# A change to a kernel

A Trainium2 kernel in raw Bass for eight cores. Each change is traced through the code before it is run; then its result is given, and at the end why.

## The inputs

The reference program's inputs, by name, type and shape, before any split over the cores:

~~~text
x: float32 [16, 512, 512]
ctx_1024: float32 [16, 512, 512]
g_xattn: float32 [1]
g_ffn: float32 [1]
L0_ffn_w1: float32 [2048, 512]
L0_ffn_b1: float32 [2048]
L0_ffn_w2: float32 [512, 2048]
L0_ffn_b2: float32 [512]
~~~

## The kernel

This version passes the check below. Parts that the changes do not touch are left out, as marked.

~~~python
from contextlib import ExitStack
import numpy as np
import concourse.bass as bass
from concourse import mybir
ALU = mybir.AluOpType
ACT = mybir.ActivationFunctionType
F32 = mybir.dt.float32
F32R = mybir.dt.float32r
F16 = mybir.dt.float16
F8 = mybir.dt.float8e4
CORES = 8
P = 128
HEADS = 16
LOCAL = 128
NEG = -1e9
EPS = 1e-5
BLK = 4
DC = 4
GRP = 4
GROUPS = HEADS // GRP
PAIRS = HEADS // 2
HALF = 2
BIG = 3.0e38
ROWS = 3 * (512 // HEADS)
QUERIES = 3
K_DIRECT, Q_DIRECT = 2, 1
PROBS = 2
PE_SUMS = 10
W1_STAGES = 4
W2_PIECES = 16
EXP_LAG = 2
NMAX_LAG = GRP
NMAXT_LAG = GRP + 3
ROWS_LAG = GRP + 3
ST_LAG = 9
EXPT_LAG = ST_LAG + 1
SELECT_LAG = EXPT_LAG + GRP - 1
PV_LAG = ST_LAG + 6
LAST_PV = HEADS - GRP + PV_LAG + 2
OUT_COPY_AT = LAST_PV + 1
OUT_AT = LAST_PV + 3
ATTN_AT = OUT_AT
# ... lines 43 to 45 left out
XT_AT = NORM2_AT + 1
QT_AT = -20
STATS1_AT, NORM1_AT, Q_HI_AT, Q_LO_AT = QT_AT - 8, QT_AT - 5, QT_AT - 4, QT_AT - 2
KT_AT = -24
K_HI_AT, K_LO_AT = KT_AT - 6, KT_AT - 5
FFN_AT = HEADS * (HALF - 1) + XT_AT + 4
FFN1_RATE, FFN2_RATE = 8, 4
WARM_UP = {K_HI_AT: 7, QT_AT + 1: 3} | {t: 2 for t in range(11)}
W1_AT, W1_STEP = 1, 4
W2_AT, W2_STEP = FFN_AT - 8, 2
BULK_AT = 16
def window(qb):
    lo, hi = max(0, qb - 1), min(BLK - 1, qb + 1)
    return lo, hi - lo + 1, (lo - qb + 1) * P
def key_due(t, at, blocks):
    return [n for n in range(blocks) if t == at + (2 if n == 1 else HEADS * n)]
def query_due(t, at, blocks):
    return [n for n in range(blocks) if t == at + HEADS * n + (7 if n == 1 else 0)]
def head(t, lag, blocks):
    s = t - lag
    return [(s // HEADS, s % HEADS, s)] if 0 <= s < HEADS * blocks else []
def unit(t, lag, blocks):
    return [(n, h // GRP, s // GRP) for n, h, s in head(t, lag, blocks) if h % GRP == 0]
def flamingo_block(nc, x, ctx_in, g_xattn, g_ffn, w1t, b1t, w2t, b2, picks, out):
    NB, N, D = x.shape
    FT = w1t.shape[0]
    F = FT * P
    DH = D // HEADS
    SCALE = float(DH) ** -0.5
    BLOCKS = NB * BLK
    HALVES = BLOCKS // HALF
    FFN1_SLOTS = FT * 3 * DC // FFN1_RATE
    FFN2_SLOTS = FT // FFN2_RATE
    FFN_SLOTS = FFN1_SLOTS + HALF * FFN2_SLOTS
    assert N == BLK * P and D == DC * P and F == FT * P and FFN_SLOTS == HALF * HEADS
    def due(t, at):
        return [n for n in range(BLOCKS) if t == HEADS * n + at]
    def ffn1_done_at(s, f):
        return FFN_AT + FFN_SLOTS * s + (3 * DC * (f + 1) - 1) // FFN1_RATE
    def ffn2_done_at(n):
        return FFN_AT + FFN_SLOTS * (n // HALF) + FFN1_SLOTS + FFN2_SLOTS * (n % HALF + 1) - 1
    def sums_on_pe(u):
        return u < PE_SUMS
    def pe_groups(n):
        return min(GROUPS, max(0, PE_SUMS - GROUPS * n))
    def sums_due(t, at):
        return [n for n in range(BLOCKS) if pe_groups(n) and t == HEADS * n + GRP * (pe_groups(n) - 1) + at]
    def rsums(n):
        return sum(1 + (0 < pe_groups(i) < GROUPS) for i in range(n + 1))
    CLOCK = range(K_HI_AT, FFN_AT + FFN_SLOTS * HALVES + 4)
    with ExitStack() as stack:
        def sb(name, shape, dt):
            return stack.enter_context(nc.sbuf_tensor(name, shape, dt))
        def bank(name):
            return stack.enter_context(nc.psum_tensor(name, [P, 512], F32))
        def sem(name):
            return stack.enter_context(nc.semaphore(name))
        ctx_sb = [sb(f"ctx_sb{b}", [P, BLK, D], F32) for b in range(NB)]
        x1 = [sb(f"x1_{b}", [P, BLK, D], F32) for b in range(NB)]
        norm1 = sb("norm1", [P, D], F32)
        norm2 = sb("norm2", [P, 2, D], F32)
        q_split = sb("q_split", [P, 2, HEADS, 2, DH], F16)
        k_split = sb("k_split", [P, 2, HEADS, 2, DH], F16)
        queries = sb("queries", [P, QUERIES, HEADS, P], F16)
        keys = sb("keys", [P, BLK, HEADS, P], F16)
# ... lines 111 to 114 left out
        w2_q = sb("w2_q", [P, FT, D], F8)
        xt_hi = sb("xt_hi", [P, DC, 2, HALF, P], F32R)
        xt_lo = sb("xt_lo", [P, DC, 2, HALF, P], F32R)
        hq = sb("hq", [P, FT, 2, HALF * P], F8)
        masked = sb("masked", [P, 3, 3 * P], F32)
        probs_t = sb("probs_t", [P, PROBS, GRP, 3 * P], F32)
        nmax = sb("nmax", [P, 2, P - ROWS], F16)
        out_t = sb("out_t", [P, GROUPS * P], F32)
        sums_t = hq[:, 0:FT // 4].rearrange("p f s t -> p (f s t)").bitcast(F32)
        attn = sb("attn", [P, D], F32)
        y16 = sb("y16", [P, HALF, D], F16)
        y = sb("y", [P, HALF, D], F32)
        mask = sb("mask", [P, 3 * P], F32)
        ident = sb("ident", [P, P], F32)
        ident16 = sb("ident16", [P, P], F16)
        ones = sb("ones", [P, DH], F32)
        b1_sb = sb("b1_sb", [P, FT], F32)
        b2_q = sb("b2_q", [P, D], F16)
        gates = sb("gates", [P, 2], F32)
        tg = sb("tg", [P, 2], F32)
        nbias = sb("nbias", [P, BLOCKS * HEADS], F32)
        sums = sb("sums", [P, BLOCKS, HEADS], F32)
        rsum = sb("rsum", [P, HEADS], F32)
        stats1 = sb("stats1", [P, BLOCKS, 6], F32)
        aggr1 = sb("aggr1", [P, BLOCKS, 2], F32)
# ... lines 140 to 146 left out
        s_bank = [bank(f"s_bank{i}") for i in range(2)]
        t_bank = [bank(f"t_bank{i}") for i in range(2)]
        f_bank = [bank(f"f_bank{i}") for i in range(2)]
        o_bank = bank("o_bank")
        m_bank = bank("m_bank")
        consts_ready, small_in = sem("consts_ready"), sem("small_in")
        ones_ready, nmax_ready = sem("ones_ready"), sem("nmax_ready")
# ... lines 154 to 158 left out
        w2_landed = [sem(f"w2_landed{i}") for i in range(2)]
        w1_hi_done, w1_lo_done, w2_done = sem("w1_hi_done"), sem("w1_lo_done"), sem("w2_done")
# ... lines 161 to 163 left out
        q_hi_done, q_lo_done = sem("q_hi_done"), sem("q_lo_done")
# ... lines 165 to 167 left out
        q_packed, k_packed = sem("q_packed"), sem("k_packed")
        q_rows = [sem(f"q_rows{i}") for i in range(QUERIES)]
        k_rows = [sem(f"k_rows{i}") for i in range(BLK)]
        scores_done, max_done, exp_done = sem("scores_done"), sem("max_done"), sem("exp_done")
        nmax_hi_done, nmax_done = sem("nmax_hi_done"), sem("nmax_done")
        nmaxT_done, nmax_rows = sem("nmaxT_done"), sem("nmax_rows")
        st_done, expt_done, sel_done, pv_done = sem("st_done"), sem("expt_done"), sem("sel_done"), sem("pv_done")
        sums_copied, sums_picked, rsum_done = sem("sums_copied"), sem("sums_picked"), sem("rsum_done")
        out_copied, outT_done, attn_done, x1_done = sem("out_copied"), sem("outT_done"), sem("attn_done"), sem("x1_done")
# ... lines 177 to 184 left out
        def x1_of(n):
            return x1[n // BLK][:, n % BLK, :]
        def ctx_of(n):
            return ctx_sb[n // BLK][:, n % BLK, :]
        def by_head(rows):
            return rows.rearrange("p (h d) -> p h d", h=HEADS)
        def place(h):
            return h % 2 * PAIRS + h // 2
        def group_of(block, g):
            return block.rearrange("p (o e) t -> p o e t", o=2)[:, :, g * GRP // 2:(g + 1) * GRP // 2, :]
        def nmax_broadcast():
            rows = m_bank[ROWS:P, :].bitcast(F16)[:, 0:P]
            return rows.unsqueeze(1).unsqueeze(1).broadcast_to([P - ROWS, 2, GRP // 2, P])
        def k_rows_of(n):
            return 16 * sum(1 if i < K_DIRECT else 4 for i in range(n % BLK, n + 1, BLK))
        def q_rows_of(n):
            return 16 * sum(1 if i < Q_DIRECT else 4 for i in range(n % QUERIES, n + 1, QUERIES))
        def xt_of(xt, n):
            return xt[:, :, n // HALF % 2, n % HALF, :]
        selects = []
        for u in range(BLOCKS * GROUPS):
            qb = u // GROUPS % BLK
            selects += [(u, 0, True)] if qb > 0 else []
            selects += [(u, (window(qb)[1] - 1) * P, False)] if qb < BLK - 1 else []
        def last_select(u):
            return sum(1 for v, _, _ in selects if v <= u)
        def w1_tile(f):
            return slice(None), slice(None), slice(f * P, (f + 1) * P)
        def w1_stage(f):
            i = f % W1_STAGES
            quarter = FT // 4
            buffer = (hq[:, (i + 1) * quarter:(i + 2) * quarter].rearrange("p f s t -> p (f s t)") if i < 3
                      else y16[:].rearrange("p t d -> p (t d)"))
            return buffer.bitcast(F32).rearrange("p (c o) -> p c o", c=DC)
        def w2_stage(k):
            return y[:, k % 2, :]
# ... lines 221 to 229 left out
        def split_bank(kind, n):
            return {("kT", 0): o_bank, ("kT", 1): f_bank[0], ("qT", 0): m_bank}.get((kind, n), m_bank)[:].bitcast(F16)
# ... lines 232 to 291 left out
        def _(pool):
# ... lines 293 to 307 left out
            for t in CLOCK:
# ... lines 309 to 318 left out
                for n, g, u in unit(t, SELECT_LAG, BLOCKS):
                    pool.wait_ge(expt_done, GRP * (u + 1))
                    for v, col, before in selects:
                        if v == u:
                            corner = probs_t[:, u % PROBS, :, col:col + P]
                            nc.gpsimd.affine_select(out=corner, in_=corner, compare_op=ALU.is_ge, fill=0.0, base=0,
                                                    pattern=[[0, GRP], [-1 if before else 1, P]],
                                                    channel_multiplier=1 if before else -1).then_inc(sel_done, 1)
                for f in range(FT):
                    for part in range(2):
                        if t == W1_AT + W1_STEP * f + 1 + part:
                            pool.wait_ge(w1_hi_done, f + 1)
                            rows = slice(part * DC // 2, (part + 1) * DC // 2)
                            nc.gpsimd.tensor_tensor(w1_lo[w1_tile(f)][:, rows], w1_stage(f)[:, rows],
                                                    w1_hi[w1_tile(f)][:, rows].bitcast(F32), ALU.subtract
                                                    ).then_inc(w1_lo_done, 1)
        @block.scalar
        def _(act):
            for t in CLOCK:
                for s in range(HALVES):
                    for f in range(FT):
                        if t == ffn1_done_at(s, f) + 1:
                            act.wait_ge(ffn1_done, s * FT + f + 1)
                            if s * FT + f == 0:
                                act.wait_ge(sums_picked, -(-PE_SUMS // GROUPS))
                            if s * FT + f == FT // 4:
                                act.wait_ge(w1_lo_done, 2 * FT)
                            nc.scalar.activation(hq[:, f, s % 2, :], f_bank[(f + 1) % 2][:, 0:HALF * P], ACT.Relu,
                                                 bias=b1_sb[:, f:f + 1], saturate=False).then_inc(hq_done, 1)
                if t == 2:
                    act.wait_ge(small_in, 64)
                    nc.scalar.activation(tg[:], gates[:], ACT.Tanh).then_inc(gates_ready, 1)
                for n, h, m in head(t, EXPT_LAG, BLOCKS):
                    u, width = m // GRP, window(n % BLK)[1]
                    act.wait_ge(st_done, m + 1)
                    if h % GRP == 0 and u >= PROBS:
                        act.wait_ge(pv_done, u - PROBS + 1)
                    nc.scalar.activation(probs_t[:, u % PROBS, h % GRP, 0:width * P],
                                         t_bank[m % 2][:, 0:width * P], ACT.Exp, scale=SCALE).then_inc(expt_done, 1)
                for n in sums_due(t, PV_LAG + 3):
                    cols = pe_groups(n) * P
                    act.wait_ge(pv_done, GROUPS * n + pe_groups(n))
                    if n > 0:
                        act.wait_ge(sums_picked, n)
                    nc.scalar.activation(sums_t[:, 0:cols], f_bank[n % 2][:, 0:cols], ACT.Copy).then_inc(sums_copied, 1)
                for n, h, m in head(t, EXP_LAG, BLOCKS):
                    if not sums_on_pe(m // GRP):
                        act.wait_ge(max_done, m + 1)
                        scaled = masked[:, m % 3, 0:window(n % BLK)[1] * P]
                        nc.scalar.activation(scaled, scaled, ACT.Exp, bias=nbias[:, m:m + 1], scale=-1.0,
                                             accum_out=sums[:, n, h:h + 1]).then_inc(exp_done, 1)
                for f in range(FT):
                    if t == W1_AT + W1_STEP * f:
                        act.wait_ge(w1_landed[f % W1_STAGES], 16 * (f // W1_STAGES + 1))
                        nc.scalar.activation(w1_hi[w1_tile(f)], w1_stage(f), ACT.Copy).then_inc(w1_hi_done, 1)
                for n, g, u in unit(t, ROWS_LAG, BLOCKS):
                    if sums_on_pe(u):
                        act.wait_ge(nmaxT_done, u + 1)
                        nc.scalar.activation(
                            group_of(queries[ROWS:P, n % QUERIES], g), nmax_broadcast(), ACT.Copy).then_inc(nmax_rows, 1)
                for n in query_due(t, Q_HI_AT, BLOCKS):
                    act.wait_ge(norm1_done, n + 1)
                    if n >= 2:
                        act.wait_ge(qT_done, n - 1)
                    nc.scalar.activation(q_split[:, n % 2, :, 0, :], by_head(norm1[:]), ACT.Copy).then_inc(q_hi_done, 1)
                for n in due(t, XT_AT):
                    act.wait_ge(xT_done, n + 1)
# ... lines 386 to 405 left out
        def _(dve):
            for t in CLOCK:
# ... lines 408 to 464 left out
                for n in range(BLOCKS):
                    if t == ffn2_done_at(n) + 1:
                        dve.wait_ge(ffn2_done, n + 1)
                        dve.wait_ge(b2_ready, 1)
                        if n >= HALF:
                            dve.wait_ge(y_done, n - HALF + 1)
                        nc.vector.tensor_tensor(y16[:, n % HALF, :], f_bank[(n + 1) % HALF][:], b2_q[:], ALU.add).then_inc(y16_done, 1)
                for n, g, u in unit(t, ROWS_LAG, BLOCKS):
                    if not sums_on_pe(u):
                        dve.wait_ge(nmaxT_done, u + 1)
                        nc.vector.tensor_copy(
                            group_of(queries[ROWS:P, n % QUERIES], g), nmax_broadcast()).then_inc(nmax_rows, 1)
                for n, g, u in unit(t, NMAX_LAG, BLOCKS):
                    dve.wait_ge(max_done, GRP * (u + 1))
                    if u == 0:
                        dve.wait_ge(nmax_ready, 1)
                    if u >= 2:
                        dve.wait_ge(nmaxT_done, u - 1)
                    nc.vector.tensor_scalar(nmax[:, u % 2, 0:GRP], nbias[:, GRP * u:GRP * (u + 1)], 1 / SCALE, None, ALU.mult
                                            ).then_inc(nmax_done if sums_on_pe(u) else nmax_hi_done, 1)
                for n, h, m in head(t, 0, BLOCKS):
                    _, width, col = window(n % BLK)
                    dve.wait_ge(scores_done, m + 1)
                    if m - 3 >= PE_SUMS * GRP:
                        dve.wait_ge(exp_done, m - 3 - PE_SUMS * GRP + 1)
                    nc.vector.tensor_tensor_reduce(masked[:, m % 3, 0:width * P], s_bank[m % 2][:, 0:width * P],
                                                   mask[:, col:col + width * P], -SCALE, BIG, ALU.add, ALU.min,
                                                   accum_out=nbias[:, m:m + 1]).then_inc(max_done, 1)
                for n in sums_due(t, PV_LAG + 4):
                    heads = pe_groups(n) * GRP
                    if n > 0:
                        dve.wait_ge(attn_done, n)
                    dve.wait_ge(sums_picked, n + 1)
                    nc.vector.reciprocal(rsum[:, 0:heads], f_bank[n % 2][:, 0:heads]).then_inc(rsum_done, 1)
                for n in due(t, ATTN_AT):
                    if n > 0:
                        dve.wait_ge(attn_done, n)
                    heads = pe_groups(n) * GRP
                    if heads < HEADS:
                        dve.wait_ge(exp_done, HEADS * (n + 1) - GRP * PE_SUMS)
                        nc.vector.reciprocal(rsum[:, heads:], sums[:, n, heads:]).then_inc(rsum_done, 1)
                    dve.wait_ge(rsum_done, rsums(n))
                    dve.wait_ge(outT_done, n + 1)
                    if n > 0:
                        dve.wait_ge(x1_done, n)
                    nc.vector.tensor_tensor(by_head(attn[:]), by_head(m_bank[:]),
                                            rsum[:].unsqueeze(2).broadcast_to([P, HEADS, DH]), ALU.mult).then_inc(attn_done, 1)
                for n in due(t, X1_AT):
                    dve.wait_ge(attn_done, n + 1)
# ... lines 514 to 537 left out
                for n in query_due(t, NORM1_AT, BLOCKS):
                    dve.wait_ge(rstd1_done, n + 1)
                    if n > 0:
                        dve.wait_ge(q_lo_done, n)
                    nc.vector.tensor_scalar(norm1[:], x1_of(n), aggr1[:, n, 0:1],
                                            rstd1[:, n:n + 1], ALU.subtract, ALU.mult).then_inc(norm1_done, 1)
                for n, g, u in unit(t, NMAX_LAG, BLOCKS):
                    if not sums_on_pe(u):
                        dve.wait_ge(nmax_hi_done, u - PE_SUMS + 1)
                        nc.vector.scalar_tensor_tensor(out=nmax[:, u % 2, GRP:2 * GRP], in0=nbias[:, GRP * u:GRP * (u + 1)],
                                                       scalar=1 / SCALE, in1=nmax[:, u % 2, 0:GRP], op0=ALU.mult,
                                                       op1=ALU.subtract).then_inc(nmax_done, 1)
                for k in range(W2_PIECES):
                    if t == W2_AT + W2_STEP * k:
                        dve.wait_ge(w2_landed[k % 2], 16 * (k // 2 + 1))
                        nc.vector.tensor_copy(w2_q[:, k, :], w2_stage(k), saturate=False).then_inc(w2_done, 1)
                for n in query_due(t, Q_LO_AT, BLOCKS):
                    dve.wait_ge(q_hi_done, n + 1)
                    nc.vector.tensor_tensor(q_split[:, n % 2, :, 1, :], by_head(norm1[:]),
                                            q_split[:, n % 2, :, 0, :], ALU.subtract).then_inc(q_lo_done, 1)
        @block.tensor
        def _(pe):
            pe.wait_ge(consts_ready, 6)
# ... lines 561 to 576 left out
            def transpose_pairs(to, split):
                for pair in range(PAIRS):
                    last = nc.tensor.transpose(to[:, pair * P:(pair + 1) * P],
                                               split[:, 2 * pair:2 * pair + 2].rearrange("p h a d -> p (h a d)"), ident16[:])
                return last
            def m_bank_jobs(t, place):
                for i, (at, when, kind, n) in enumerate(jobs):
                    if (at, when) != (t, place):
                        continue
                    wait_m_bank(i)
                    if kind == "kT":
                        pe.wait_ge(k_lo_done, n + 1)
                        transpose_pairs(split_bank(kind, n), k_split[:, n % 2]).then_inc(kT_done, 1)
                    elif kind == "qT":
                        pe.wait_ge(q_lo_done, n + 1)
                        transpose_pairs(split_bank(kind, n), q_split[:, n % 2]).then_inc(qT_done, 1)
                    elif kind == "nmaxT":
                        pe.wait_ge(nmax_done, n + 1)
                        nc.tensor.transpose(m_bank[ROWS:P, :].bitcast(F16)[:, 0:P], nmax[:, n % 2, :],
                                            ident16[:]).then_inc(nmaxT_done, 1)
                    else:
                        if kind == "out":
                            pe.wait_ge(out_copied, n + 1)
                        else:
                            pe.wait_ge(norm2_done, n + 1)
                        src = out_t[:] if kind == "out" else norm2[:, n % 2, :]
                        for c in range(DC):
                            last = nc.tensor.transpose(m_bank[:, c * P:(c + 1) * P], src[:, c * P:(c + 1) * P], ident[:])
                        last.then_inc(outT_done if kind == "out" else xT_done, 1)
            def ffn(t, part):
                s, n = divmod(t - FFN_AT, FFN_SLOTS)
                if not 0 <= s < HALVES:
                    return
                if n < FFN1_SLOTS:
                    for k in range(part * FFN1_RATE // 2, (part + 1) * FFN1_RATE // 2):
                        f, i = divmod(n * FFN1_RATE + k, 3 * DC)
                        if i == 0:
                            if f == 0:
                                pe.wait_ge(xt_lo_done, HALF * (s + 1))
                            if s == 0:
                                pe.wait_ge(w1_lo_done, 2 * (f + 1))
                            if f >= 2:
                                pe.wait_ge(hq_done, s * FT + f - 1)
                            elif s > 0:
                                pe.wait_ge(y16_done, HALF * (s - 1) + f + 1)
                            elif f == 1:
                                pe.wait_ge(rsum_done, rsums((PE_SUMS - 1) // GROUPS - 1) + 1)
                        w, xt = ((w1_hi, xt_hi), (w1_hi, xt_lo), (w1_lo, xt_hi))[i // DC]
                        last = nc.tensor.matmul(f_bank[(f + 1) % 2][:, 0:HALF * P], w[:, i % DC, f * P:(f + 1) * P],
                                                xt[:, i % DC, s % 2].rearrange("p t c -> p (t c)"),
                                                start=(i == 0), stop=(i == 3 * DC - 1))
                        if i == 3 * DC - 1:
                            last.then_inc(ffn1_done, 1)
                else:
                    tb, n = divmod(n - FFN1_SLOTS, FFN2_SLOTS)
                    for k in range(part * FFN2_RATE // 2, (part + 1) * FFN2_RATE // 2):
                        f = n * FFN2_RATE + k
                        if f == 0 and tb == 0:
                            if s == 0:
                                pe.wait_ge(w2_done, W2_PIECES)
                            pe.wait_ge(hq_done, s * FT + FT - 1)
                        if f == FT - FFN2_RATE and tb == 0:
                            pe.wait_ge(hq_done, (s + 1) * FT)
                        last = nc.tensor.matmul(f_bank[(tb + 1) % 2][:], hq[:, f, s % 2, tb * P:(tb + 1) * P], w2_q[:, f, :],
                                                start=(f == 0), stop=(f == FT - 1))
                    if f == FT - 1:
                        last.then_inc(ffn2_done, 1)
            for t in CLOCK:
                m_bank_jobs(t, 0)
                for n, h, m in head(t, ST_LAG, BLOCKS):
                    lo, width, _ = window(n % BLK)
                    if h == 0 and n < BLK:
                        for kb in range(0 if n == 0 else n + 1, lo + width):
                            pe.wait_ge(picks_landed[kb], 16)
                    if h % GRP == 0:
                        pe.wait_ge(nmax_rows, m // GRP + 1)
                    if m >= 2:
                        pe.wait_ge(expt_done, m - 1)
                    for j in range(width):
                        last = nc.tensor.matmul(t_bank[m % 2][:, j * P:(j + 1) * P], keys[:, lo + j, place(h), :],
                                                queries[:, n % QUERIES, place(h), :], start=True, stop=True)
                    last.then_inc(st_done, 1)
                for _ in range(WARM_UP.get(t, 0)):
                    nc.tensor.matmul(f_bank[1][:, 0:P], ident[:], ident[:], start=True, stop=True)
                for n, h, m in head(t, 0, BLOCKS):
                    b, qb = divmod(n, BLK)
                    lo, width, _ = window(qb)
                    if h == 0:
                        pe.wait_ge(q_rows[n % QUERIES], q_rows_of(n))
                        for kb in range(0 if qb == 0 else qb + 1, lo + width):
                            pe.wait_ge(k_rows[kb], k_rows_of(b * BLK + kb))
                    if m >= 2:
                        pe.wait_ge(max_done, m - 1)
                    nc.tensor.matmul(s_bank[m % 2][:, 0:width * P], queries[0:ROWS, n % QUERIES, place(h), :],
                                     keys[0:ROWS, lo:lo + width, place(h), :], start=True, stop=True).then_inc(scores_done, 1)
                ffn(t, 0)
                m_bank_jobs(t, 1)
                ffn(t, 1)
                m_bank_jobs(t, 2)
                for n in sums_due(t, PV_LAG + 4):
                    pe.wait_ge(sums_copied, n + 1)
                    for g in range(pe_groups(n)):
                        last = nc.tensor.matmul(f_bank[n % 2][:, g * GRP:(g + 1) * GRP], sums_t[:, g * P:(g + 1) * P],
                                                ident[:, 0:P:DH], start=True, stop=True)
                    last.then_inc(sums_picked, 1)
                m_bank_jobs(t, 3)
                for n, h, m in head(t, PV_LAG, BLOCKS):
                    (lo, width, _), (g, step), u = window(n % BLK), divmod(h, GRP), m // GRP
# ... lines 685 to 688 left out
                    if step > 0:
                        pe.wait_ge(sel_done, last_select(u) - width + 1 + step)
                    else:
                        pe.wait_ge(expt_done, GRP * (u + 1))
                        if u == 0:
                            pe.wait_ge(ones_ready, 1)
                        if g == 0 and n > 0:
                            pe.wait_ge(out_copied, n)
                        if g == 0 and sums_on_pe(u) and n >= 2:
                            pe.wait_ge(rsum_done, rsums(n - 2))
                    for dst in (o_bank, f_bank[n % 2]) if sums_on_pe(u) else (o_bank,):
                        for h4 in range(GRP):
                            at = (g * GRP + h4) * DH
                            values = ctx_sb[n // BLK][:, lo + j, at:at + DH] if dst is o_bank else ones[:]
                            last = nc.tensor.matmul(dst[h4 * DH:(h4 + 1) * DH, g * P:(g + 1) * P], values,
                                                    probs_t[:, u % PROBS, h4, j * P:(j + 1) * P],
                                                    start=(step == 0), stop=(step == width - 1))
                    if step == width - 1:
                        last.then_inc(pv_done, 1)
def kernel(**inputs):
    import concourse.bacc as bacc
# ... lines 710 to 713 left out
    hidden, width = w1.shape
# ... lines 715 to 727 left out
    for name, a in arrays.items():
        shape = (per_core,) + a.shape[1:] if name in own else a.shape
        args.append(nc.dram_tensor(f"in_{name}", shape, mybir.dt.from_np(a.dtype), kind="ExternalInput").ap())
    args.append(nc.dram_tensor("out_y", (per_core,) + arrays["x"].shape[1:], F32, kind="ExternalOutput").ap())
# ... lines 732 to 739 left out
~~~

## The check

Each version is built for the chip and then run in the instruction-level simulator with its race detector on. The run must end, and the outputs must be finite and agree with the reference within bounds. A version can fail by a data race, a semaphore race, a deadlock, NaN or inf, wrong values, a read of memory that it has not written, or a refusal by the build. The simulator fills memory that was never written with NaN and refuses most reads of bytes that still belong to an earlier tile. The race detector takes semaphore waits and drains, with what follows from them, as order. Queue order serves between TensorE's matmuls and transposes, except in the row-tile case below; on another engine it does not order a compute instruction's write after an earlier compute instruction's read, whatever the distance. It also counts as data races, when nothing orders them, two engines on one PSUM bank and 32-partition quadrant, reads included; two matmuls from different row tiles of one tiling mode into one bank and quadrant; and two Pool instructions in which different Q7 cores both read or both write the same 16 partitions, the cores being counted from each operand's start partition. A wait on an engine's compute instruction covers its earlier compute instructions. Most reads of SBUF or PSUM bytes last written under another tensor's name are refused, padding included.

## Change 1, to the kernel above

~~~diff
--- before.py
+++ after.py
@@ -25,17 +25,18 @@
 QUERIES = 3
 K_DIRECT, Q_DIRECT = 2, 1
 PROBS = 2
-PE_SUMS = 10
+PE_FULL = 12
 W1_STAGES = 4
 W2_PIECES = 16
-EXP_LAG = 2
-NMAX_LAG = GRP
-NMAXT_LAG = GRP + 3
-ROWS_LAG = GRP + 3
-ST_LAG = 9
+NMAXT_LAG = GRP + 1
+ROWS_LAG = GRP + 1
+ST_LAG = 7
 EXPT_LAG = ST_LAG + 1
 SELECT_LAG = EXPT_LAG + GRP - 1
 PV_LAG = ST_LAG + 6
+ONES_LAG = PV_LAG + 2
+PICK_AT = HEADS - GRP + ONES_LAG + 2
+SPARE = 3 * P
 LAST_PV = HEADS - GRP + PV_LAG + 2
 OUT_COPY_AT = LAST_PV + 1
 OUT_AT = LAST_PV + 3
@@ -48,11 +49,11 @@
 STATS1_AT, NORM1_AT, Q_HI_AT, Q_LO_AT = QT_AT - 8, QT_AT - 5, QT_AT - 4, QT_AT - 2
 KT_AT = -24
 K_HI_AT, K_LO_AT = KT_AT - 6, KT_AT - 5
-FFN_AT = HEADS * (HALF - 1) + XT_AT + 4
+FFN_AT = HEADS * (HALF - 1) + XT_AT + 2
 FFN1_RATE, FFN2_RATE = 8, 4
 WARM_UP = {K_HI_AT: 7, QT_AT + 1: 3} | {t: 2 for t in range(11)}
 W1_AT, W1_STEP = 1, 4
-W2_AT, W2_STEP = FFN_AT - 8, 2
+W2_AT, W2_STEP = FFN_AT - 10, 2
 BULK_AT = 16
 def window(qb):
     lo, hi = max(0, qb - 1), min(BLK - 1, qb + 1)
@@ -84,14 +85,10 @@
         return FFN_AT + FFN_SLOTS * s + (3 * DC * (f + 1) - 1) // FFN1_RATE
     def ffn2_done_at(n):
         return FFN_AT + FFN_SLOTS * (n // HALF) + FFN1_SLOTS + FFN2_SLOTS * (n % HALF + 1) - 1
-    def sums_on_pe(u):
-        return u < PE_SUMS
-    def pe_groups(n):
-        return min(GROUPS, max(0, PE_SUMS - GROUPS * n))
-    def sums_due(t, at):
-        return [n for n in range(BLOCKS) if pe_groups(n) and t == HEADS * n + GRP * (pe_groups(n) - 1) + at]
-    def rsums(n):
-        return sum(1 + (0 < pe_groups(i) < GROUPS) for i in range(n + 1))
+    def ones_due(t):
+        return [u for n, g, u in unit(t, ONES_LAG, BLOCKS)]
+    T_TILES = [t for t in range(FFN_AT + FFN_SLOTS * HALVES) if head(t, ST_LAG, BLOCKS) or ones_due(t)]
+    S_TILES = [t for t in range(FFN_AT + FFN_SLOTS * HALVES) if head(t, 0, BLOCKS) or due(t, PICK_AT)]
     CLOCK = range(K_HI_AT, FFN_AT + FFN_SLOTS * HALVES + 4)
     with ExitStack() as stack:
         def sb(name, shape, dt):
@@ -116,11 +113,12 @@
         xt_hi = sb("xt_hi", [P, DC, 2, HALF, P], F32R)
         xt_lo = sb("xt_lo", [P, DC, 2, HALF, P], F32R)
         hq = sb("hq", [P, FT, 2, HALF * P], F8)
-        masked = sb("masked", [P, 3, 3 * P], F32)
+        masked = sb("masked", [P, 2, 3 * P], mybir.dt.bfloat16)
+        psum_t = sb("psum_t", [P, 2, GRP, P], F32)
         probs_t = sb("probs_t", [P, PROBS, GRP, 3 * P], F32)
         nmax = sb("nmax", [P, 2, P - ROWS], F16)
         out_t = sb("out_t", [P, GROUPS * P], F32)
-        sums_t = hq[:, 0:FT // 4].rearrange("p f s t -> p (f s t)").bitcast(F32)
+        sums_t = sb("sums_t", [P, GROUPS * P], F32)
         attn = sb("attn", [P, D], F32)
         y16 = sb("y16", [P, HALF, D], F16)
         y = sb("y", [P, HALF, D], F32)
@@ -132,8 +130,6 @@
         b2_q = sb("b2_q", [P, D], F16)
         gates = sb("gates", [P, 2], F32)
         tg = sb("tg", [P, 2], F32)
-        nbias = sb("nbias", [P, BLOCKS * HEADS], F32)
-        sums = sb("sums", [P, BLOCKS, HEADS], F32)
         rsum = sb("rsum", [P, HEADS], F32)
         stats1 = sb("stats1", [P, BLOCKS, 6], F32)
         aggr1 = sb("aggr1", [P, BLOCKS, 2], F32)
@@ -168,8 +164,8 @@
         q_packed, k_packed = sem("q_packed"), sem("k_packed")
         q_rows = [sem(f"q_rows{i}") for i in range(QUERIES)]
         k_rows = [sem(f"k_rows{i}") for i in range(BLK)]
-        scores_done, max_done, exp_done = sem("scores_done"), sem("max_done"), sem("exp_done")
-        nmax_hi_done, nmax_done = sem("nmax_hi_done"), sem("nmax_done")
+        scores_done, max_done = sem("scores_done"), sem("max_done")
+        padd_done, psum_done, sums_done = sem("padd_done"), sem("psum_done"), sem("sums_done")
         nmaxT_done, nmax_rows = sem("nmaxT_done"), sem("nmax_rows")
         st_done, expt_done, sel_done, pv_done = sem("st_done"), sem("expt_done"), sem("sel_done"), sem("pv_done")
         sums_copied, sums_picked, rsum_done = sem("sums_copied"), sem("sums_picked"), sem("rsum_done")
@@ -208,6 +204,10 @@
             selects += [(u, (window(qb)[1] - 1) * P, False)] if qb < BLK - 1 else []
         def last_select(u):
             return sum(1 for v, _, _ in selects if v <= u)
+        def width_of(u):
+            return window(u // GROUPS % BLK)[1]
+        def wide_before(u):
+            return sum(1 for v in range(PE_FULL, u) if width_of(v) == 3)
         def w1_tile(f):
             return slice(None), slice(None), slice(f * P, (f + 1) * P)
         def w1_stage(f):
@@ -324,6 +324,27 @@
                             nc.gpsimd.affine_select(out=corner, in_=corner, compare_op=ALU.is_ge, fill=0.0, base=0,
                                                     pattern=[[0, GRP], [-1 if before else 1, P]],
                                                     channel_multiplier=1 if before else -1).then_inc(sel_done, 1)
+                    if u >= PE_FULL:
+                        pool.wait_ge(sel_done, last_select(u))
+                        if u - 2 >= PE_FULL:
+                            pool.wait_ge(sums_done, u - 1)
+                        part = [probs_t[:, u % PROBS, :, j * P:(j + 1) * P] for j in range(width_of(u))]
+                        total = psum_t[:, u % 2]
+                        if width_of(u) == 3:
+                            nc.gpsimd.tensor_tensor(total, part[0], part[1], ALU.add).then_inc(padd_done, 1)
+                            pool.wait_ge(padd_done, wide_before(u) + 1)
+                            nc.gpsimd.tensor_tensor(total, total, part[2], ALU.add).then_inc(psum_done, 1)
+                        else:
+                            nc.gpsimd.tensor_tensor(total, part[0], part[1], ALU.add).then_inc(psum_done, 1)
+                for n in query_due(t, Q_LO_AT, BLOCKS):
+                    if n >= 2:
+                        pool.wait_ge(q_hi_done, n + 1)
+                        nc.gpsimd.tensor_tensor(q_split[:, n % 2, :, 1, :], by_head(norm1[:]),
+                                                q_split[:, n % 2, :, 0, :], ALU.subtract).then_inc(q_lo_done, 1)
+                for k in range(W2_PIECES):
+                    if t == W2_AT + W2_STEP * k:
+                        pool.wait_ge(w2_landed[k % 2], 16 * (k // 2 + 1))
+                        nc.gpsimd.tensor_copy(w2_q[:, k, :], w2_stage(k), saturate=False).then_inc(w2_done, 1)
                 for f in range(FT):
                     for part in range(2):
                         if t == W1_AT + W1_STEP * f + 1 + part:
@@ -339,43 +360,42 @@
                     for f in range(FT):
                         if t == ffn1_done_at(s, f) + 1:
                             act.wait_ge(ffn1_done, s * FT + f + 1)
-                            if s * FT + f == 0:
-                                act.wait_ge(sums_picked, -(-PE_SUMS // GROUPS))
-                            if s * FT + f == FT // 4:
-                                act.wait_ge(w1_lo_done, 2 * FT)
+                            if s == 0 and f in (FT // 4, FT // 2, 3 * FT // 4):
+                                act.wait_ge(w1_lo_done, 2 * (FT - W1_STAGES + 4 * f // FT))
                             nc.scalar.activation(hq[:, f, s % 2, :], f_bank[(f + 1) % 2][:, 0:HALF * P], ACT.Relu,
                                                  bias=b1_sb[:, f:f + 1], saturate=False).then_inc(hq_done, 1)
                 if t == 2:
                     act.wait_ge(small_in, 64)
                     nc.scalar.activation(tg[:], gates[:], ACT.Tanh).then_inc(gates_ready, 1)
-                for n, h, m in head(t, EXPT_LAG, BLOCKS):
-                    u, width = m // GRP, window(n % BLK)[1]
-                    act.wait_ge(st_done, m + 1)
-                    if h % GRP == 0 and u >= PROBS:
-                        act.wait_ge(pv_done, u - PROBS + 1)
-                    nc.scalar.activation(probs_t[:, u % PROBS, h % GRP, 0:width * P],
-                                         t_bank[m % 2][:, 0:width * P], ACT.Exp, scale=SCALE).then_inc(expt_done, 1)
-                for n in sums_due(t, PV_LAG + 3):
-                    cols = pe_groups(n) * P
-                    act.wait_ge(pv_done, GROUPS * n + pe_groups(n))
-                    if n > 0:
-                        act.wait_ge(sums_picked, n)
-                    nc.scalar.activation(sums_t[:, 0:cols], f_bank[n % 2][:, 0:cols], ACT.Copy).then_inc(sums_copied, 1)
-                for n, h, m in head(t, EXP_LAG, BLOCKS):
-                    if not sums_on_pe(m // GRP):
-                        act.wait_ge(max_done, m + 1)
-                        scaled = masked[:, m % 3, 0:window(n % BLK)[1] * P]
-                        nc.scalar.activation(scaled, scaled, ACT.Exp, bias=nbias[:, m:m + 1], scale=-1.0,
-                                             accum_out=sums[:, n, h:h + 1]).then_inc(exp_done, 1)
+                if t - 1 in T_TILES:
+                    tile = t_bank[T_TILES.index(t - 1) % 2]
+                    for u in ones_due(t - 1):
+                        act.wait_ge(sums_done, u + 1)
+                        for n, h, m in head(t - 1, ST_LAG, BLOCKS):
+                            act.wait_ge(st_done, m + 1)
+                        if u % GROUPS == 0 and u > 0:
+                            act.wait_ge(sums_picked, u // GROUPS)
+                        nc.scalar.activation(sums_t[:, u % GROUPS * P:(u % GROUPS + 1) * P], tile[:, SPARE:SPARE + P],
+                                             ACT.Copy).then_inc(sums_copied, 1)
+                    for n, h, m in head(t - 1, ST_LAG, BLOCKS):
+                        u, width = m // GRP, window(n % BLK)[1]
+                        act.wait_ge(st_done, m + 1)
+                        if h % GRP == 0 and u >= PROBS:
+                            act.wait_ge(pv_done, u - PROBS + 1)
+                            if u - PROBS < PE_FULL:
+                                act.wait_ge(sums_done, u - PROBS + 1)
+                            else:
+                                act.wait_ge(psum_done, u - PROBS - PE_FULL + 1)
+                        nc.scalar.activation(probs_t[:, u % PROBS, h % GRP, 0:width * P], tile[:, 0:width * P],
+                                             ACT.Exp, scale=SCALE).then_inc(expt_done, 1)
                 for f in range(FT):
                     if t == W1_AT + W1_STEP * f:
                         act.wait_ge(w1_landed[f % W1_STAGES], 16 * (f // W1_STAGES + 1))
                         nc.scalar.activation(w1_hi[w1_tile(f)], w1_stage(f), ACT.Copy).then_inc(w1_hi_done, 1)
                 for n, g, u in unit(t, ROWS_LAG, BLOCKS):
-                    if sums_on_pe(u):
-                        act.wait_ge(nmaxT_done, u + 1)
-                        nc.scalar.activation(
-                            group_of(queries[ROWS:P, n % QUERIES], g), nmax_broadcast(), ACT.Copy).then_inc(nmax_rows, 1)
+                    act.wait_ge(nmaxT_done, u + 1)
+                    nc.scalar.activation(
+                        group_of(queries[ROWS:P, n % QUERIES], g), nmax_broadcast(), ACT.Copy).then_inc(nmax_rows, 1)
                 for n in query_due(t, Q_HI_AT, BLOCKS):
                     act.wait_ge(norm1_done, n + 1)
                     if n >= 2:
@@ -469,41 +489,26 @@
                         if n >= HALF:
                             dve.wait_ge(y_done, n - HALF + 1)
                         nc.vector.tensor_tensor(y16[:, n % HALF, :], f_bank[(n + 1) % HALF][:], b2_q[:], ALU.add).then_inc(y16_done, 1)
-                for n, g, u in unit(t, ROWS_LAG, BLOCKS):
-                    if not sums_on_pe(u):
-                        dve.wait_ge(nmaxT_done, u + 1)
-                        nc.vector.tensor_copy(
-                            group_of(queries[ROWS:P, n % QUERIES], g), nmax_broadcast()).then_inc(nmax_rows, 1)
-                for n, g, u in unit(t, NMAX_LAG, BLOCKS):
-                    dve.wait_ge(max_done, GRP * (u + 1))
-                    if u == 0:
-                        dve.wait_ge(nmax_ready, 1)
-                    if u >= 2:
-                        dve.wait_ge(nmaxT_done, u - 1)
-                    nc.vector.tensor_scalar(nmax[:, u % 2, 0:GRP], nbias[:, GRP * u:GRP * (u + 1)], 1 / SCALE, None, ALU.mult
-                                            ).then_inc(nmax_done if sums_on_pe(u) else nmax_hi_done, 1)
-                for n, h, m in head(t, 0, BLOCKS):
-                    _, width, col = window(n % BLK)
-                    dve.wait_ge(scores_done, m + 1)
-                    if m - 3 >= PE_SUMS * GRP:
-                        dve.wait_ge(exp_done, m - 3 - PE_SUMS * GRP + 1)
-                    nc.vector.tensor_tensor_reduce(masked[:, m % 3, 0:width * P], s_bank[m % 2][:, 0:width * P],
-                                                   mask[:, col:col + width * P], -SCALE, BIG, ALU.add, ALU.min,
-                                                   accum_out=nbias[:, m:m + 1]).then_inc(max_done, 1)
-                for n in sums_due(t, PV_LAG + 4):
-                    heads = pe_groups(n) * GRP
-                    if n > 0:
-                        dve.wait_ge(attn_done, n)
-                    dve.wait_ge(sums_picked, n + 1)
-                    nc.vector.reciprocal(rsum[:, 0:heads], f_bank[n % 2][:, 0:heads]).then_inc(rsum_done, 1)
+                if t in S_TILES:
+                    tile = s_bank[S_TILES.index(t) % 2]
+                    for n, h, m in head(t, 0, BLOCKS):
+                        _, width, col = window(n % BLK)
+                        u = m // GRP
+                        dve.wait_ge(scores_done, m + 1)
+                        if m == 0:
+                            dve.wait_ge(nmax_ready, 1)
+                        if h % GRP == 0 and u >= 2:
+                            dve.wait_ge(nmaxT_done, u - 1)
+                        nc.vector.tensor_tensor_reduce(masked[:, m % 2, 0:width * P], tile[:, 0:width * P],
+                                                       mask[:, col:col + width * P], -1.0, BIG, ALU.add, ALU.min,
+                                                       accum_out=nmax[:, u % 2, h % GRP:h % GRP + 1]).then_inc(max_done, 1)
+                    for n in due(t, PICK_AT):
+                        dve.wait_ge(sums_picked, n + 1)
+                        if n > 0:
+                            dve.wait_ge(attn_done, n)
+                        nc.vector.reciprocal(rsum[:], tile[:, SPARE:SPARE + HEADS]).then_inc(rsum_done, 1)
                 for n in due(t, ATTN_AT):
-                    if n > 0:
-                        dve.wait_ge(attn_done, n)
-                    heads = pe_groups(n) * GRP
-                    if heads < HEADS:
-                        dve.wait_ge(exp_done, HEADS * (n + 1) - GRP * PE_SUMS)
-                        nc.vector.reciprocal(rsum[:, heads:], sums[:, n, heads:]).then_inc(rsum_done, 1)
-                    dve.wait_ge(rsum_done, rsums(n))
+                    dve.wait_ge(rsum_done, n + 1)
                     dve.wait_ge(outT_done, n + 1)
                     if n > 0:
                         dve.wait_ge(x1_done, n)
@@ -541,20 +546,11 @@
                         dve.wait_ge(q_lo_done, n)
                     nc.vector.tensor_scalar(norm1[:], x1_of(n), aggr1[:, n, 0:1],
                                             rstd1[:, n:n + 1], ALU.subtract, ALU.mult).then_inc(norm1_done, 1)
-                for n, g, u in unit(t, NMAX_LAG, BLOCKS):
-                    if not sums_on_pe(u):
-                        dve.wait_ge(nmax_hi_done, u - PE_SUMS + 1)
-                        nc.vector.scalar_tensor_tensor(out=nmax[:, u % 2, GRP:2 * GRP], in0=nbias[:, GRP * u:GRP * (u + 1)],
-                                                       scalar=1 / SCALE, in1=nmax[:, u % 2, 0:GRP], op0=ALU.mult,
-                                                       op1=ALU.subtract).then_inc(nmax_done, 1)
-                for k in range(W2_PIECES):
-                    if t == W2_AT + W2_STEP * k:
-                        dve.wait_ge(w2_landed[k % 2], 16 * (k // 2 + 1))
-                        nc.vector.tensor_copy(w2_q[:, k, :], w2_stage(k), saturate=False).then_inc(w2_done, 1)
                 for n in query_due(t, Q_LO_AT, BLOCKS):
-                    dve.wait_ge(q_hi_done, n + 1)
-                    nc.vector.tensor_tensor(q_split[:, n % 2, :, 1, :], by_head(norm1[:]),
-                                            q_split[:, n % 2, :, 0, :], ALU.subtract).then_inc(q_lo_done, 1)
+                    if n < 2:
+                        dve.wait_ge(q_hi_done, n + 1)
+                        nc.vector.tensor_tensor(q_split[:, n % 2, :, 1, :], by_head(norm1[:]),
+                                                q_split[:, n % 2, :, 0, :], ALU.subtract).then_inc(q_lo_done, 1)
         @block.tensor
         def _(pe):
             pe.wait_ge(consts_ready, 6)
@@ -591,7 +587,7 @@
                         pe.wait_ge(q_lo_done, n + 1)
                         transpose_pairs(split_bank(kind, n), q_split[:, n % 2]).then_inc(qT_done, 1)
                     elif kind == "nmaxT":
-                        pe.wait_ge(nmax_done, n + 1)
+                        pe.wait_ge(max_done, GRP * (n + 1))
                         nc.tensor.transpose(m_bank[ROWS:P, :].bitcast(F16)[:, 0:P], nmax[:, n % 2, :],
                                             ident16[:]).then_inc(nmaxT_done, 1)
                     else:
@@ -619,8 +615,6 @@
                                 pe.wait_ge(hq_done, s * FT + f - 1)
                             elif s > 0:
                                 pe.wait_ge(y16_done, HALF * (s - 1) + f + 1)
-                            elif f == 1:
-                                pe.wait_ge(rsum_done, rsums((PE_SUMS - 1) // GROUPS - 1) + 1)
                         w, xt = ((w1_hi, xt_hi), (w1_hi, xt_lo), (w1_lo, xt_hi))[i // DC]
                         last = nc.tensor.matmul(f_bank[(f + 1) % 2][:, 0:HALF * P], w[:, i % DC, f * P:(f + 1) * P],
                                                 xt[:, i % DC, s % 2].rearrange("p t c -> p (t c)"),
@@ -643,6 +637,29 @@
                         last.then_inc(ffn2_done, 1)
             for t in CLOCK:
                 m_bank_jobs(t, 0)
+                if t in T_TILES:
+                    k = T_TILES.index(t)
+                    tile = t_bank[k % 2]
+                    if k >= 2:
+                        for n, h, m in head(T_TILES[k - 2], ST_LAG, BLOCKS):
+                            pe.wait_ge(expt_done, m + 1)
+                        for u in ones_due(T_TILES[k - 2]):
+                            pe.wait_ge(sums_copied, u + 1)
+                    for u in ones_due(t):
+                        if u == 0:
+                            pe.wait_ge(ones_ready, 1)
+                        if u < PE_FULL:
+                            pe.wait_ge(expt_done, GRP * (u + 1))
+                            pe.wait_ge(sel_done, last_select(u))
+                            parts = [probs_t[:, u % PROBS, :, j * P:(j + 1) * P] for j in range(width_of(u))]
+                        else:
+                            pe.wait_ge(psum_done, u - PE_FULL + 1)
+                            parts = [psum_t[:, u % 2]]
+                        for j, part in enumerate(parts):
+                            for h4 in range(GRP):
+                                last = nc.tensor.matmul(tile[h4 * DH:(h4 + 1) * DH, SPARE:SPARE + P], ones[:], part[:, h4, :],
+                                                        start=(j == 0), stop=(j == len(parts) - 1))
+                        last.then_inc(sums_done, 1)
                 for n, h, m in head(t, ST_LAG, BLOCKS):
                     lo, width, _ = window(n % BLK)
                     if h == 0 and n < BLK:
@@ -650,14 +667,26 @@
                             pe.wait_ge(picks_landed[kb], 16)
                     if h % GRP == 0:
                         pe.wait_ge(nmax_rows, m // GRP + 1)
-                    if m >= 2:
-                        pe.wait_ge(expt_done, m - 1)
                     for j in range(width):
-                        last = nc.tensor.matmul(t_bank[m % 2][:, j * P:(j + 1) * P], keys[:, lo + j, place(h), :],
+                        last = nc.tensor.matmul(tile[:, j * P:(j + 1) * P], keys[:, lo + j, place(h), :],
                                                 queries[:, n % QUERIES, place(h), :], start=True, stop=True)
                     last.then_inc(st_done, 1)
                 for _ in range(WARM_UP.get(t, 0)):
                     nc.tensor.matmul(f_bank[1][:, 0:P], ident[:], ident[:], start=True, stop=True)
+                if t in S_TILES:
+                    k = S_TILES.index(t)
+                    tile = s_bank[k % 2]
+                    if k >= 2:
+                        for n, h, m in head(S_TILES[k - 2], 0, BLOCKS):
+                            pe.wait_ge(max_done, m + 1)
+                        for n in due(S_TILES[k - 2], PICK_AT):
+                            pe.wait_ge(rsum_done, n + 1)
+                    for n in due(t, PICK_AT):
+                        pe.wait_ge(sums_copied, GROUPS * (n + 1))
+                        for g in range(GROUPS):
+                            last = nc.tensor.matmul(tile[:, SPARE + g * GRP:SPARE + (g + 1) * GRP], sums_t[:, g * P:(g + 1) * P],
+                                                    ident[:, 0:P:DH], start=True, stop=True)
+                        last.then_inc(sums_picked, 1)
                 for n, h, m in head(t, 0, BLOCKS):
                     b, qb = divmod(n, BLK)
                     lo, width, _ = window(qb)
@@ -665,20 +694,12 @@
                         pe.wait_ge(q_rows[n % QUERIES], q_rows_of(n))
                         for kb in range(0 if qb == 0 else qb + 1, lo + width):
                             pe.wait_ge(k_rows[kb], k_rows_of(b * BLK + kb))
-                    if m >= 2:
-                        pe.wait_ge(max_done, m - 1)
-                    nc.tensor.matmul(s_bank[m % 2][:, 0:width * P], queries[0:ROWS, n % QUERIES, place(h), :],
+                    nc.tensor.matmul(tile[:, 0:width * P], queries[0:ROWS, n % QUERIES, place(h), :],
                                      keys[0:ROWS, lo:lo + width, place(h), :], start=True, stop=True).then_inc(scores_done, 1)
                 ffn(t, 0)
                 m_bank_jobs(t, 1)
                 ffn(t, 1)
                 m_bank_jobs(t, 2)
-                for n in sums_due(t, PV_LAG + 4):
-                    pe.wait_ge(sums_copied, n + 1)
-                    for g in range(pe_groups(n)):
-                        last = nc.tensor.matmul(f_bank[n % 2][:, g * GRP:(g + 1) * GRP], sums_t[:, g * P:(g + 1) * P],
-                                                ident[:, 0:P:DH], start=True, stop=True)
-                    last.then_inc(sums_picked, 1)
                 m_bank_jobs(t, 3)
                 for n, h, m in head(t, PV_LAG, BLOCKS):
                     (lo, width, _), (g, step), u = window(n % BLK), divmod(h, GRP), m // GRP
@@ -690,19 +711,14 @@
                         pe.wait_ge(sel_done, last_select(u) - width + 1 + step)
                     else:
                         pe.wait_ge(expt_done, GRP * (u + 1))
-                        if u == 0:
-                            pe.wait_ge(ones_ready, 1)
                         if g == 0 and n > 0:
                             pe.wait_ge(out_copied, n)
-                        if g == 0 and sums_on_pe(u) and n >= 2:
-                            pe.wait_ge(rsum_done, rsums(n - 2))
-                    for dst in (o_bank, f_bank[n % 2]) if sums_on_pe(u) else (o_bank,):
-                        for h4 in range(GRP):
-                            at = (g * GRP + h4) * DH
-                            values = ctx_sb[n // BLK][:, lo + j, at:at + DH] if dst is o_bank else ones[:]
-                            last = nc.tensor.matmul(dst[h4 * DH:(h4 + 1) * DH, g * P:(g + 1) * P], values,
-                                                    probs_t[:, u % PROBS, h4, j * P:(j + 1) * P],
-                                                    start=(step == 0), stop=(step == width - 1))
+                    for h4 in range(GRP):
+                        at = (g * GRP + h4) * DH
+                        last = nc.tensor.matmul(o_bank[h4 * DH:(h4 + 1) * DH, g * P:(g + 1) * P],
+                                                ctx_sb[n // BLK][:, lo + j, at:at + DH],
+                                                probs_t[:, u % PROBS, h4, j * P:(j + 1) * P],
+                                                start=(step == 0), stop=(step == width - 1))
                     if step == width - 1:
                         last.then_inc(pv_done, 1)
 def kernel(**inputs):
~~~

### Trace

1. Hunks in order.
 - Constants: `PE_FULL = 12`, `ST_LAG = 7`. This gives EXPT_LAG 8, SELECT_LAG 11, PV_LAG 13, ONES_LAG 15, PICK_AT 29, SPARE 384, LAST_PV 27, ATTN_AT 30. NMAXT_LAG and ROWS_LAG become 5.
 - `FFN_AT` and `W2_AT` each move by 2 against their anchors.
 - Helpers `T_TILES` and `S_TILES` number the bank uses.
 - SBUF: `masked` is bf16 with two slots; `psum_t` and a separate `sums_t` are new; `nbias` and `sums` go.
 - Semaphores: `padd_done`, `psum_done`, `sums_done` replace `exp_done`, `nmax_hi_done`, `nmax_done`.
 - Pool: adds for u >= 12, `q_lo` for n >= 2, the w2 casts.
 - ACT: three hq waits, sums copies from t_bank, all nmax rows.
 - DVE: the reduce writes `nmax` directly; the reciprocal reads s_bank.
 - PE: ones matmuls in t_bank columns 384:512, pick matmuls in s_bank from column 384; f_bank no longer takes sums.

2. Does the nmax arithmetic still hold? The old reduce gave min(-SCALE*(s+mask)), then multiplied by 1/SCALE. The new one uses scale -1.0, so it gives -max directly. F16 rounding shifts both numerator and denominator, since every sum now comes from `probs_t`. `masked` reaches about 5.7e9, which bf16 holds. Nothing reads it. The values agree.

3. Columns 4 to 31 of `nmax`: in the old kernel PE-sum units wrote only 0:GRP and the transpose read all 32. The first reduce still waits `nmax_ready`, now at m == 0. Slot reuse: at h%4 == 0, u >= 2 there is `dve.wait_ge(nmaxT_done, u - 1)`, which covers the transpose of u-2. The transpose waits `max_done, GRP * (n + 1)`. Ordered.

4. Is `accum_out` in F16 legal? The reduction is min, not a sum, and VectorE computes in fp32 internally per the Trainium skill's VectorE page. It does not say whether the builder restricts the dtype of this output. This stays an open build risk.

5. `masked` WAW: m writes slot m%2 after m-2. DVE waits `scores_done m+1`; PE issued that matmul after `max_done` for tile k-2. Tiles t = 0..16*BLOCKS-1 are consecutive, so that is m-2. Ordered.

6. s_bank sharing. At t = 29, k = 29, bank 1. PE waits max_done 28 (tile 27), then `sums_copied, 4`, writes columns 384:400, then writes scores to 0:width*128 <= 384. Both groups are single matmuls with start, so a later start clears only has_written bits; the PSUM page says data stays. DVE waits `scores_done 30` before any read, then `sums_picked 1`. PE returns to the bank at t = 31 after max_done 30 and rsum_done 1. With BLOCKS = 8 the last pick is t = 141, index 128, bank 0; tile 126 is awaited. No collision.

7. t_bank sharing. Unit u at t = 4u+15. For u = 0, t = 15, k = 8, bank 0: PE waits expt_done 7 for tile t = 13. Then come expt_done 4, selects, and ones matmuls into quadrants h4. j is outer, h4 inner, so each quadrant's start at j = 0 clears only its own zero region; j = 1 accumulates. The ST matmul follows with its own start after the groups have ended. ACT at t = 16 waits sums_done and st_done 9 before reading. PE at t = 17 waits expt_done 9 and `sums_copied, 1`. A unit-only tile (BLOCKS = 8: t = 135, 139) is handled by the same loops. Would `tile` be stale? The T block sets it before ST and the S block before scores. No.

8. `sums_t`: the copy of u = 4n waits `sums_picked, n` before overwriting slice 0. Pick waits 4(n+1) copies. ACT copies u = 3 at t = 28, pick is at 29. All sixteen columns of `rsum` are written; DVE waits `attn_done, n` first, and the attention multiply waits `rsum_done, n + 1`. The removed attn_done wait there is covered by `x1_done, n`, as X1 waits attn_done.

9. `probs_t` reuse. ACT for u waits pv_done u-1, and sums_done u-1 when u-2 < 12, else psum_done u-13. For u = 14: psum_done 1, the Pool add of unit 12. For u = 13: sums_done 12, unit 11. Readers are covered.

10. Pool adds. u = 12 (block 3, qb 3) has width 2: one add, psum_done 1. u = 16 is qb 0, width 2. u = 20, width 3: `wide_before(20)` is 0, so the wait is padd_done 1 before the in-place second add. `psum_t` reuse waits sums_done u-1, covering u-2. The adds wait `sel_done, last_select(u)`, which orders them after Pool's own selects in `probs_t`.

11. `q_lo` on two engines: can increments mix? Pool's n = 2 waits q_hi_done 3; ACT waited norm1_done 3; DVE's norm1 for n = 2 waited `q_lo_done, 2`. DVE's two increments precede Pool's. q_split reuse goes through ACT's `qT_done, n - 1`. norm1 rewriting waits q_lo_done. No semaphore race.

12. w2 casts: Pool waits w2_landed; PE waits `w2_done` 16 before ffn2. Later writes into y follow ffn2_done and so all casts. They end at FFN_AT+20, before ffn2 at FFN_AT+24. Operands are SBUF. The issuer of the w2 DMA is not printed.

13. hq as w1 staging. f = 4 waits 26, so tile 12's two parts are finished (stage 0, quarter 1). f = 8 waits 28 (tile 13), f = 12 waits 30 (tile 14). Stage 3 is y16, protected by PE's wait for 32 at f = 15. Quarter 0 no longer holds sums. Exact.

14. Removed f_bank waits: the f == 1 rsum wait protected sums that no longer sit there. The kT n = 1 use of f_bank[0] is drained through `k_rows[1]`, awaited by the first scores. Fine.

15. Deadlock ticks: select at 4u+11 needs ACT at the same tick; that ACT tick needs psum_done from 4u'+11 with u' two units back. nmaxT at 4u+5 needs max from 4u+3; ST at 4u+7 needs rows from 4u+5. No cycle in the printed waits. `jobs` and `wait_m_bank` are left out, as is NORM2_AT, from which XT_AT follows, so their new interleaving is unseen.

16. Space: masked -3072, psum_t +4096, sums_t +2048; nbias and sums -512 each at BLOCKS = 8: net +2048 bytes per partition. The printed tensors with two 32 KiB w1 arrays come near 204 KiB of 208; lines 111 to 114 and 140 to 146 are hidden, so the total cannot be formed. PSUM still has eight banks.

17. Weighing: no printed fault. Riskiest access is the scores and pick sharing of s_bank, closed by `pe.wait_ge(rsum_done, n + 1)` beside the max_done wait. Residual risks are the F16 accumulator at build, SBUF space, and unseen m_bank jobs. The forecast is a pass.

Verdict before the run: it passes the check (chance of passing: 73 in 100).

### Result

The version passed the check. It also gave the right result on a Trainium2 chip.

## Why change 1 passed

A near version failed with a data race:

~~~text
PsumBankConflict: PSUM bank conflict (core 0): Activation READ(t_bank0) and the earlier PE WRITE(t_bank0) both use PSUM bank 2, partitions 0-31, and nothing orders them: the earlier instruction is PE instruction #132 and engine Activation is only synchronized with PE instructions through #130.
Prior Instruction I-2078 :  PE Matmult out=[dt.float32@t_bank0_set+128:[[512, 128], [1, 128]]] in=[dt.float16@queries_set+512:[[6144, 128], [1, 128]], dt.float16@keys_set+2560:[[8192, 128], [1, 128]]] start_tensor_calc=True stop_tensor_calc=True tile_size=(128, 128) tile_position=(0, 0)  update:S[st_done]++1
[cut]
~~~

From that version to this one:

~~~diff
--- before.py
+++ after.py
@@ -361,6 +361,6 @@
                         if t == ffn1_done_at(s, f) + 1:
                             act.wait_ge(ffn1_done, s * FT + f + 1)
-                            if s * FT + f == FT // 4:
-                                act.wait_ge(w1_lo_done, 2 * FT)
+                            if s == 0 and f in (FT // 4, FT // 2, 3 * FT // 4):
+                                act.wait_ge(w1_lo_done, 2 * (FT - W1_STAGES + 4 * f // FT))
                             nc.scalar.activation(hq[:, f, s % 2, :], f_bank[(f + 1) % 2][:, 0:HALF * P], ACT.Relu,
                                                  bias=b1_sb[:, f:f + 1], saturate=False).then_inc(hq_done, 1)
@@ -372,4 +372,6 @@
                     for u in ones_due(t - 1):
                         act.wait_ge(sums_done, u + 1)
+                        for n, h, m in head(t - 1, ST_LAG, BLOCKS):
+                            act.wait_ge(st_done, m + 1)
                         if u % GROUPS == 0 and u > 0:
                             act.wait_ge(sums_picked, u // GROUPS)
~~~

The weakest place is the `t_bank` tile that holds two users. At t = 15 PE puts unit 0's ones matmuls in columns 384:512 of `t_bank[0]`, then issues head 8's two score-transpose matmuls into columns 0:256 of that bank. At t = 16 ACT copies out `tile[:, SPARE:SPARE + P]`. `act.wait_ge(sums_done, u + 1)` covers only the ones matmuls. The columns differ, but the deciding rule, stated by the PSUM skill page and enforced by the message, goes by bank and 32-partition quadrant.

The near version had only that wait. Its message names an ACT read of `t_bank0` against PE #132, with ACT synchronized through #130. #132 writes at `t_bank0_set+128` and carries `S[st_done]++1`. Its offsets, `queries_set+512` and `keys_set+2560`, give place 4 and key block 1, so it is head 8's second matmul. #130 is likely the last ones matmul; the message does not name it.

The added `act.wait_ge(st_done, m + 1)`, here 9, orders the copy after both matmuls. In the other direction PE waits for `expt_done` and `sums_copied` of tile k-2 before it reuses the bank. The base kernel kept these sums in `f_bank[n % 2]` and copied them after `pv_done`, so no score matmul shared their bank.

`s_bank` needs the same care: DVE waits `scores_done, m + 1` before its reads.

The trace in hindsight. The forecast was right. Step 7 decided it: at t = 16 ACT waits `sums_done` 1 and `st_done` 9 before the copy, and PE returns at t = 17 after `expt_done` 9 and `sums_copied` 1. Step 17 ranked the `s_bank` sharing as riskiest, while the near version broke in `t_bank`, which step 7 had already closed. The pass settles step 4's doubt about the F16 `accum_out`, step 16's about space, and step 15's about the `m_bank` jobs, whose lines are left out. Steps 12 and 14 also lean on left-out lines, for the later writers of `y` and for the copy out of `f_bank[0]`.

To carry over. When a change puts a second result into spare columns of a PSUM bank, check that each reader on another engine waits for every matmul issued into that bank and quadrant before the reuse wait, not only for those that made its columns.
